# A change to a kernel

A Trainium2 kernel in raw Bass. Each change is traced through the code before it is run; then its result is given, and at the end why.

## The inputs

From the reference program:

~~~python
kernel_name = 'mk_flamingo_gated_d2_seqx_r4_29f782'
~~~

The reference program's inputs, by name, type and shape:

~~~text
x: float32 [8, 256, 256]
ctx_1024: float32 [8, 77, 256]
mask_1x1xSxS2_bk1: bool [1, 1, 256, 77]
g_xattn: float32 [2]
g_ffn: float32 [2]
L0_xattn_Wq: float32 [256, 256]
L0_xattn_bq: float32 [256]
L0_xattn_Wk: float32 [256, 256]
L0_xattn_bk: float32 [256]
L0_xattn_Wv: float32 [256, 256]
L0_xattn_bv: float32 [256]
L0_xattn_Wp: float32 [256, 256]
L0_xattn_bp: float32 [256]
L0_ffn_input_patterns: float32 [2048, 256]
L0_ffn_process_input_weights: float32 [1024, 2048]
L0_ffn_process_values: float32 [1024, 128]
L0_ffn_output_input_weights: float32 [2048, 128]
L0_ffn_output_patterns: float32 [2048, 256]
L1_xattn_Wq: float32 [256, 256]
L1_xattn_bq: float32 [256]
L1_xattn_Wk: float32 [256, 256]
L1_xattn_bk: float32 [256]
L1_xattn_Wv: float32 [256, 256]
L1_xattn_bv: float32 [256]
L1_xattn_Wo: float32 [256, 256]
L1_xattn_bo: float32 [256]
L1_ffn_gate_w: float32 [16, 256]
L1_ffn_Wg: float32 [16, 512, 256]
L1_ffn_Wu: float32 [16, 512, 256]
L1_ffn_Wd: float32 [16, 256, 512]
L1_ffn_Ws_g: float32 [512, 256]
L1_ffn_Ws_u: float32 [512, 256]
L1_ffn_Ws_d: float32 [256, 512]
~~~

## The kernel

This version passes the check below. Parts that the changes do not touch are left out, as marked.

~~~python
from contextlib import ExitStack
import concourse.bass as bass
from concourse import mybir
from concourse.alu_op_type import AluOpType as ALU
ACT = mybir.ActivationFunctionType
AX = mybir.AxisListType.X
F32 = mybir.dt.float32
BF16 = mybir.dt.bfloat16
F32R = mybir.dt.float32r
U16 = mybir.dt.uint16
U8 = mybir.dt.uint8
U32 = mybir.dt.uint32
I32 = mybir.dt.int32
P = 128
B, S, D = 8, 256, 256
T = B * S
DC = D // P
H, HD, SK = 16, 16, 77
NG, GH = 3, 6
GR = GH * HD
KB = B * SK
NI, NP_, NO, DV = 2048, 1024, 2048, 128
TOP_I, TOP_P, TOP_O = NI // 8, NP_ // 8, NO // 8
E, F, CAP = 16, 512, 32
FC = F // P
EPS = 1e-5
MASKED = -float(2.0 ** 100)
C_ID, C_ONE, C_TRI, C_PAR, C_PW, C_DIG, C_SEL, C_IOTA, C_HM, C_PERM, C_GATE, C_END = (
    0, 128, 256, 384, 448, 452, 468, 476, 508, 514, 610, 614)
RADIX, DIGITS = 16, 4
def flamingo_kernel(nc, x_d, ctx_d, gates_d, mask_d, maskT_d, const_d, kone_d,
                    ropeA_d, ropeB_d, attn_d, pat_d, piw_d,
                    pv_d, oiw_d, op_d, gate_d, wg_d, wu_d, wd_d, sg_d, su_d, sd_d, out_d):
    with ExitStack() as ctx:
        def sem(name):
            return ctx.enter_context(nc.semaphore(name))
        starts = {}
        def rounded(name, where, at, cols):
            t = nc.alloc_sbuf_tensor_at(name, [P, cols], F32R, offset=starts[where] + 4 * at)
            return t[:, :]
        def region(name, cols):
            whole = ctx.enter_context(nc.sbuf_tensor(name, [P, cols], F32))
            starts[name] = nc.sbuf_base - 4 * cols
            at = [0]
            def take(n, start=None):
                lo = at[0] if start is None else start
                at[0] = lo + n
                assert at[0] <= cols, (name, at[0], cols)
                return whole[:, lo:lo + n]
            def used(multiple):
                at[0] = -(-at[0] // multiple) * multiple
                return at[0]
# ... lines 53 to 68 left out
        ident, onesf = cst[:, C_ID:C_ONE], cst[:, C_ONE:C_TRI]
        par = cst[:, C_PAR:C_PW].rearrange("p (a m) -> p a m", a=2)
        pw, digit = cst[:, C_PW:C_DIG], cst[:, C_DIG:C_SEL]
        sel8, iota = cst[:, C_SEL:C_IOTA], cst[:, C_IOTA:C_HM]
# ... lines 73 to 86 left out
        TK_AT = keep_used(8)
# ... lines 88 to 106 left out
        big, _ = region("big", 19456)
# ... lines 108 to 111 left out
        XT = big(E * DC * S, 2048).rearrange("p (e c t) -> p e c t", e=E, c=DC)
        EO = big(4 * B * D, 0).rearrange("p (g b d) -> p g b d", g=4, b=B)
        xn_all = big(T // P * D, 10240).rearrange("p (t d) -> p t d", d=D)
        vp, _ = region("vp", 8192)
        V = vp(B * D).rearrange("p (b d) -> p b d", b=B)
        Vpad = vp(2 * H * 32).rearrange("p (s h m) -> p s h m", s=2, h=H)
        PT_AT = B * D + 2 * H * 32
        PT = vp(H * S, PT_AT).rearrange("p (h q) -> p h q", h=H)
        mpad_s = vp(2 * NG * P)
        mpad = mpad_s.rearrange("p (t g m) -> p t g m", t=2, g=NG)
        GWT = vp(B * 4 * S, 0).rearrange("p (b g t) -> p b g t", b=B, g=4)
        PAT_AT = 9576
# ... lines 124 to 143 left out
        WCOLS = 2 * DC * F + FC * D
# ... lines 145 to 151 left out
        SHARED = 2
        KEEP_X, KEEP_XN = T // P * D, T // P * D + DC * T
        hhi_s, hlo_s = rounded("hhi_s", "big", 6144, 2048), rounded("hlo_s", "big", 8192, 2048)
# ... lines 155 to 157 left out
        ghi = ctx.enter_context(nc.sbuf_tensor("ghi", [P, DC * E], F32R))[:, :]
        glo = ctx.enter_context(nc.sbuf_tensor("glo", [P, DC * E], F32R))[:, :]
        eo = [a.rearrange("p (t d) -> p t d", t=2) for a in (xnT_b_s, wpad_s)]
        G = [rounded(f"G{j}", "keep", at, 1024).rearrange("p (t n) -> p t n", t=2)
             for j, at in enumerate((KEEP_XN, KEEP_X))]
        nhi = [rounded(f"nhi{j}", "big", 14336 + 1024 * j, 512).rearrange("p (t d) -> p t d", t=2) for j in range(2)]
        nlo = [rounded(f"nlo{j}", "big", 14848 + 1024 * j, 512).rearrange("p (t d) -> p t d", t=2) for j in range(2)]
        GW = [xnT_s[:, 1024 * j:1024 * j + 1024].rearrange("p (t n) -> p t n", t=2) for j in (1, 2)]
        logT = anyv[0:E, :]
        probs, sc2_s, work, posm = (tk[:, 256 * j:256 * j + 256] for j in range(4))
        sc2 = sc2_s.rearrange("p (t m) -> p t m", t=2)
        posT = wpad_s[:, 0:256].rearrange("p (t m) -> p t m", t=2)
        cum = wpad_s[:, 256:512]
        ps = ctx.enter_context(nc.psum_tensor("ps", [P, 8, 512], F32))
        ps_all = ps[:, :, :]
        PIECES = [bass.ds(1024 * j, 1024) for j in range(3)]
# ... lines 174 to 181 left out
        hval_done, hhi_done = sem("hval_done"), sem("hhi_done")
# ... lines 183 to 209 left out
        op_ps, op_copied, op_rows, x2_done = sem("op_ps"), sem("op_copied"), sem("op_rows"), sem("x2_done")
        nhi_done, nlo_done = sem("nhi_done"), sem("nlo_done")
        logT_ps, logT_done = sem("logT_ps"), sem("logT_done")
        rt_dve, rt_pe, rt_act = sem("rt_dve"), sem("rt_pe"), sem("rt_act")
        g_done, gw_done, disp_ps, disp_done = sem("g_done"), sem("gw_done"), sem("disp_ps"), sem("disp_done")
        gwt_ps, gwt_done = sem("gwt_ps"), sem("gwt_done")
        gu_ps, gelu_done, h_done, down_ps, down_done = (sem("gu_ps"), sem("gelu_done"), sem("h_done"),
                                                        sem("down_ps"), sem("down_done"))
        comb_ps, y_done = sem("comb_ps"), sem("y_done")
        block = ctx.enter_context(nc.Block())
        def bslice(b):
            return bass.ds(b * S, S)
        def ktslice(b):
            return bass.ds(b * SK, SK)
        def tiles(b):
            return bass.ds(b * 2, 2)
        def q_bank(g):
            return ps[0:GR, (5, 5, 2)[g], S * (g % 2):S * (g % 2) + S]
        EARLY = 4
        def steps(eng, layer, step):
            for b in range(2):
                step(8 * layer + b, b, b, b == 0, False, True)
            with eng.Fori(1, B // 2 - 1) as t:
                for j in range(2):
                    b = t * 2 + j
                    step(b + 8 * layer, b, j, False, False, True)
            for b in range(B - 2, B):
                step(8 * layer + b, b, b % 2, False, b == B - 1, False)
        @block.sync
        def _(sp):
            x_t = x_d.rearrange("(t p) d -> p t d", p=P)
            sp.dma_start(cst[:, 0:C_GATE], const_d).then_inc(const_in, 16)
            sp.dma_start(gates, gates_d).then_inc(const_in, 16)
            sp.dma_start(awt, attn_d[0, :, 0:2694]).then_inc(attn_in, 16)
            sp.dma_start(ctxT, ctx_d).then_inc(attn_in, 16)
            sp.dma_start(x_sb[:, 0:4, :], x_t[:, 0:4, :]).then_inc(x_in, 16)
            for s in range(2):
# ... lines 247 to 270 left out
            def load_expert(x, slot):
                for piece, d in zip(PIECES, (wg_d, wu_d, wd_d)):
                    sp.dma_start(raw[slot][:, piece], d[x]).then_inc(ew_in[slot], 16)
# ... lines 274 to 280 left out
            def expert_traffic(t, q, load):
                if load:
                    sp.wait_ge(gu_split, t * 8 + (2 * q + 4))
                    sp.wait_ge(d_split, t * 4 + (q + 2))
                    load_expert(t * 4 + (q + 3), (q + 1) % 2)
                sp.wait_ge(down_done, t * 4 + (B + q + 1))
                for g in range(4):
                    sp.dma_start(EO[32 * q:32 * q + 32, t, g::4, :], eo[q % 2][32 * g:32 * g + 32]
                                 ).then_inc(eo_moved[q % 2], 16)
# ... lines 290 to 300 left out
        def _(pool):
# ... lines 302 to 308 left out
            def inv_std(n):
                pool.wait_ge(mv_done, n * 2 + 2)
                pool.tensor_tensor(veps, mv[:, :, 1], eps, ALU.add).then_inc(veps_done, 1)
                pool.wait_ge(veps_done, n + 1)
                pool.tensor_tensor(rstd, veps, mhalf, ALU.pow).then_inc(rstd_done, 1)
            def inv_std_second(i, b):
                pool.wait_ge(fmv_done, i + 1)
                if not (isinstance(i, int) and i == 0):
                    pool.wait_ge(frstd_done, i)
                pool.tensor_tensor(fveps, fmv[:, tiles(b), 1], eps, ALU.add).then_inc(fveps_done, 1)
                pool.wait_ge(fveps_done, i + 1)
                pool.tensor_tensor(frstd[:, tiles(b)], fveps, mhalf, ALU.pow).then_inc(frstd_done, 1)
# ... lines 321 to 333 left out
            def rotary_a(b):
                pool.wait_ge(q_out_done, b * NG + NG * (B + 1))
                pool.tensor_tensor(qrot[0:GR], qraw[0:GR], ropeA[0:GR].unsqueeze(1).to_broadcast([GR, NG, S]),
                                   ALU.mult).then_inc(q_mulA, 1)
# ... lines 338 to 369 left out
                def step(i, b, s, first, last, ahead, layer=layer):
                    if last:
                        return
                    pool.wait_ge(rowmax_ps, i * 2 + 2)
                    block_keys(b + 1, 1 - s)
                    if ahead:
                        inv_std(i + 2)
                    if layer == 1:
                        rotary_a(b + 1)
                    if not first:
                        inv_std_second(i - 1, b - 1)
# ... lines 381 to 387 left out
            for b in range(B):
                pool.wait_ge(nhi_done, b + 1)
                pool.tensor_tensor(nlo[b % 2], xn_all[:, 2 * b:2 * b + 2, :], nhi[b % 2], ALU.subtract
                                   ).then_inc(nlo_done, 1)
            def low_parts(t, q):
                x, slot = t * 4 + q, q % 2
                pool.wait_ge(t_hi, x + 1)
                pool.tensor_tensor(tlo[slot], XT[:, bass.ds(x, 1), :, :].rearrange("p o c t -> p (o c t)"),
                                   thi[slot], ALU.subtract).then_inc(t_split, 1)
                pool.wait_ge(d_hi, x + 1)
                pool.tensor_tensor(wlo[slot][:, PIECES[2]], raw[slot][:, PIECES[2]], whi[slot][:, PIECES[2]],
                                   ALU.subtract).then_inc(d_split, 1)
# ... lines 400 to 403 left out
        def _(act):
            act.wait_ge(const_in, 32)
            act.activation(tg, gates, ACT.Tanh).then_inc(tanh_done, 1)
            def copy_xt(n, out, bank=2):
                act.wait_ge(xt_ps, n + 1)
                act.activation(out, ps[:, bank, :].rearrange("p (c t) -> p c t", c=DC), ACT.Copy
                               ).then_inc(xt_done, 1)
            def q_out(i, s, layer, groups):
                if layer == 0:
                    act.wait_ge(bqs_done, 1)
                for g in groups:
                    act.wait_ge(q_ps, i * NG + (1 if g == 2 else NG))
                    if layer == 0:
                        ins = act.activation(qT[0:GR, s, g, :], q_bank(g), ACT.Identity, bias=bqs[0:GR, g:g + 1],
                                             scale=-0.25)
                    else:
                        ins = act.activation(qraw[0:GR, g, :], q_bank(g), ACT.Identity, bias=bq[0:GR, g:g + 1],
                                             scale=1.0)
                    ins.then_inc(q_out_done, 1)
            def round_q(i, s, layer):
                if layer == 0:
                    act.wait_ge(q_out_done, i * NG + NG)
                else:
                    act.wait_ge(q_done, i - (B - 1))
                act.activation(qr[0:GR], qT[0:GR, s], ACT.Copy).then_inc(qr_done, 1)
            def keys_out(layer, to, done):
                for j in range(6):
                    g, nh = divmod(j, 2)
                    act.wait_ge(k_ps, 6 * layer + j + 1)
                    act.activation(to[0:GR, g, 308 * nh:308 * nh + 308], ps[0:GR, 1 + j, 0:308], ACT.Identity,
                                   bias=bk[0:GR, g:g + 1], scale=1.0).then_inc(done, 1)
            def values_out(j):
                act.wait_ge(v_ps, B + j + 1)
                act.activation(V[0:SK, 2 * j:2 * j + 2, :], ps[0:SK, 0, :].rearrange("p (b d) -> p b d", b=2),
                               ACT.Copy).then_inc(v_raw, 1)
            for layer in range(2):
                if layer == 0:
# ... lines 441 to 445 left out
                def step(i, b, s, first, last, ahead, layer=layer):
# ... lines 447 to 456 left out
                    for k in range(4):
# ... lines 458 to 462 left out
                        if last and layer == 1 and k < 3:
                            act.wait_ge(sw_in, 48)
                            act.activation(whi[SHARED][:, PIECES[k]], raw[1][:, PIECES[k]], ACT.Copy
                                           ).then_inc(sw_hi, 1)
                    if not last:
                        round_q(i + 1, 1 - s, layer)
                    elif layer == 1:
                        act.wait_ge(gate_in, 16)
                        act.activation(ghi, gate.rearrange("p c e -> p (c e)"), ACT.Copy).then_inc(gate_hi, 1)
                steps(act, layer, step)
                if layer == 1:
# ... lines 474 to 478 left out
                with act.Fori(0, 4) as t:
                    for u in range(4):
                        for g in range(4):
                            ch = t * 4 + u
                            act.wait_ge(ia_ps, t * 16 + (4 * u + g + 1))
                            for h in range(2):
                                part = ps[:, 3 + g, S * h:S * h + S]
                                ins = act.activation(part, part, ACT.Gelu,
                                                     accum_out=acts[:, bass.ds(ch * 8 + (2 * g + h), 1)])
                            ins.then_inc(ia_done[g], 1)
# ... lines 489 to 492 left out
                act.wait_ge(pr_ps, 1)
                act.activation(pcp, ps[:, 2:4, :].rearrange("p a n -> p (a n)"), ACT.Copy).then_inc(pr_copied, 1)
                act.wait_ge(pr_cols, 1)
                act.activation(acts[:, 0:64], ps[:, 4, 0:64], ACT.Gelu).then_inc(pa_done, 1)
                for j in range(6):
                    g, nh = divmod(j, 2)
                    act.wait_ge(k_perm, j + 1)
                    act.activation(kT[0:GR, g, 308 * nh:308 * nh + 308], ps[0:GR, 1 + j, 0:308], ACT.Copy
                                   ).then_inc(k_swap, 1)
                for j in range(2, 4):
# ... lines 503 to 507 left out
                act.wait_ge(op_ps, 1)
                act.activation(outp, ps[:, 5, 0:D], ACT.Copy).then_inc(op_copied, 1)
            def gelu_half(u, f):
                act.wait_ge(gu_ps, u * 2 + (f + 1))
                act.activation(hgl[:, f, :], ps[:, 2 * f, :], ACT.Gelu).then_inc(gelu_done, 1)
            for b in range(B):
                copy_xt(24 + b, xhi[:, :, bslice(b)], bank=6)
                if b > 0:
                    gelu_half((b - 1) // 2, (b - 1) % 2)
                act.wait_ge(logT_ps, b + 1)
                act.activation(logT, ps[0:E, 7, 0:S], ACT.Copy).then_inc(logT_done, 1)
            gelu_half(3, 1)
            act.wait_ge(rt_dve, 2)
            act.activation(probs, probs, ACT.Exp).then_inc(rt_act, 1)
            def round_weights(slot, piece):
                act.activation(whi[slot][:, PIECES[piece]], raw[slot][:, PIECES[piece]], ACT.Copy
                               ).then_inc(d_hi if piece == 2 else gu_hi, 1)
            def round_tokens(x, slot):
                act.activation(thi[slot], XT[:, bass.ds(x, 1), :, :].rearrange("p o c t -> p (o c t)"), ACT.Copy
                               ).then_inc(t_hi, 1)
            for h in range(8, 16):
                gelu_half(h // 2, h % 2)
                if h == 10:
                    act.wait_ge(ew_in[0], 48)
                if h in (10, 12, 14):
                    round_weights(0, (h - 10) // 2)
            def round_norms(b):
                if b >= 2:
                    act.wait_ge(disp_ps, DC * (b - 1))
                act.activation(nhi[b % 2], xn_all[:, 2 * b:2 * b + 2, :], ACT.Copy).then_inc(nhi_done, 1)
            round_norms(0)
            round_norms(1)
            for b in range(B):
                lo = 4 * (b % 2)
                for c in range(DC):
                    act.wait_ge(disp_ps, DC * b + c + 1)
                    act.activation(XT[:, :, c, 32 * b:32 * b + 32],
                                   ps[:, lo + c, :].rearrange("p (e s) -> p e s", e=E), ACT.Copy).then_inc(disp_done, 1)
                if b == B - 1:
                    act.wait_ge(disp_done, DC * B)
                    round_tokens(0, 0)
                act.wait_ge(gwt_ps, b + 1)
                act.activation(GWT[:, b].rearrange("p g t -> p (g t)"),
                               ps[:, lo + 2:lo + 4, :].rearrange("p a n -> p (a n)"), ACT.Copy
                               ).then_inc(gwt_done, 1)
                if b + 2 < B:
                    round_norms(b + 2)
            def expert_out(u, s, reused):
                act.wait_ge(down_ps, u + 1)
                if reused is not None:
                    act.wait_ge(eo_moved[s], reused)
                act.activation(eo[s], ps[:, 4 + s, :].rearrange("p (t d) -> p t d", t=2), ACT.Copy
                               ).then_inc(down_done, 1)
            def four_experts(t, first, last):
                for q in range(4):
                    u = t * 4 + (B + q)
                    slot = (q + 1) % 2
                    more = not (last and q == 3)
                    if more:
                        round_tokens(t * 4 + (q + 1), slot)
                        act.wait_ge(ew_in[slot], t * 96 + 48 * ((q + 1) // 2 + 1))
                        round_weights(slot, 0)
                    gelu_half(u, 0)
                    if more:
                        round_weights(slot, 1)
                    if not (first and q == 0):
                        expert_out(u - 1, (q - 1) % 2, None if first and q < 3 else t * 128 + 64 * ((q - 1) // 2))
                    if more:
                        round_weights(slot, 2)
                    gelu_half(u, 1)
# ... lines 578 to 583 left out
        def _(pe):
            def mm(out, lhsT, rhs, start=True, stop=True):
                return pe.matmul(out, lhsT, rhs, start=start, stop=stop, skip_group_check=True)
            def transpose_xn(n, src, bank=2):
                pe.wait_ge(xn_done, n * 2 + 2)
                for c in range(DC):
                    for t in range(2):
                        at = (c * 2 + t) * P
                        ins = pe.transpose(ps[:, bank, at:at + P], src[:, t, P * c:P * c + P], ident)
                ins.then_inc(xt_ps, 1)
            def project_q(g):
                for c in range(DC):
                    ins = mm(q_bank(g), wq[:, c, g, :], xnT_b[:, c, :], c == 0, c == DC - 1)
                ins.then_inc(q_ps, 1)
            def swap_pairs(b):
                pe.wait_ge(q_out_done, b * NG + NG * (B + 1))
                for g in range(NG):
                    ins = mm(ps[0:GR, 1 + g // 2, S * (g % 2):S * (g % 2) + S], perm[0:GR, :], qraw[0:GR, g, :])
                ins.then_inc(q_perm, 1)
            def project_out(i):
                pe.wait_ge(attn_done, i * 2 + 2)
                for t in range(2):
                    for c in range(DC):
                        ins = mm(ps[:, 0, D * t:D * t + D], attnT[:, c, P * t:P * t + P], wp[:, c, :],
                                 c == 0, c == DC - 1)
                ins.then_inc(proj_ps, 1)
            def project_keys(layer, j):
                g, nh = divmod(j, 2)
                for c in range(DC):
                    ins = mm(ps[0:GR, 1 + j, 0:308], wk[:, c, g, :], ctxT[:, c, 308 * nh:308 * nh + 308],
                             c == 0, c == DC - 1)
                ins.then_inc(k_ps, 1)
            pe.wait_ge(const_in, 32)
            for layer in range(2):
# ... lines 618 to 621 left out
                def project_values():
                    for b in range(B):
                        bank = 7 if b % 2 == 0 else 0
                        if b >= 2:
                            pe.wait_ge(v_done, 8 * layer + b - 1)
                        for c in range(DC):
                            ins = mm(ps[0:SK, bank, 0:D], ctxT[:, c, SK * b:SK * b + SK], wv[:, c, :],
                                     c == 0, c == DC - 1)
                        ins.then_inc(v_ps, 1)
# ... lines 631 to 641 left out
                if layer == 1:
                    swap_pairs(0)
                pe.wait_ge(v_done, B if layer == 0 else B + B // 2)
                pe.wait_ge(prepared, 6)
                pe.wait_ge(kone_in, 32)
# ... lines 647 to 649 left out
                    def row_scores(t):
                        for g in range(NG):
                            bank = (3, 4, 5)[g] if t == 0 else (6, 7, 1)[g]
                            out = ps[:, bank, 0:GH * SK]
                            ins = mm(out, qr[0:GR, g, P * t:P * t + P],
                                     kbr[0:GR, GH * g:GH * g + GH, :].rearrange("p h k -> p (h k)"),
                                     True, layer == 0)
                            if layer == 1:
                                ins = mm(out.rearrange("p (h k) -> p h k", k=SK), ident_b,
                                         maskb[:, t, 0:SK].unsqueeze(1).to_broadcast([P, GH, SK]), False, True)
                        ins.then_inc(rowmax_ps, 1)
# ... lines 661 to 685 left out
                    def key_scores(k):
                        for m in range(4):
                            h = 4 * k + m
                            out = ps[0:SK, 3 + 2 * (k % 2) + m // 2, S * (m % 2):S * (m % 2) + S]
                            ins = mm(out, kbd[:, s, h, :], qT[:, s, h // GH, :], True, layer == 0)
                            if layer == 1:
                                ins = mm(out, ident_b[:, 0:SK], maskTb, False, True)
                        ins.then_inc(score_ps, 1)
                    def weigh_values(c):
                        bank = 7 if c == 0 else 0
                        for den in range(2):
                            for a in range(2):
                                for j in range(4):
                                    h = 8 * c + 2 * j + a
                                    lhsT = par[:, a, :] if den else Vpad[:, s, h, :]
                                    ins = mm(ps[32 * j:32 * j + 32, bank, S * den:S * den + S], lhsT, PT[:, h, :],
                                             a == 0, a == 1)
                        ins.then_inc(pv_ps, 1)
# ... lines 704 to 753 left out
                def keys(j):
                    if j == 0:
                        pe.wait_ge(attn_in, 48)
                    project_keys(1, j)
                def swapped_keys(j):
                    g, nh = divmod(j, 2)
                    pe.wait_ge(k_raw, j + 1)
                    mm(ps[0:GR, 1 + j, 0:308], perm[0:GR, :], kraw[0:GR, g, 308 * nh:308 * nh + 308]
                       ).then_inc(k_perm, 1)
                def values(j):
                    if j > 0:
                        pe.wait_ge(v_raw, j)
                    for h in range(2):
                        for c in range(DC):
                            at = SK * (2 * j + h)
                            ins = mm(ps[0:SK, 0, D * h:D * h + D], ctxT[:, c, at:at + SK], wv[:, c, :],
                                     c == 0, c == DC - 1)
                    ins.then_inc(v_ps, 1)
                def seen_keys(_):
                    pe.wait_ge(prepared, 6)
                    pe.wait_ge(v_raw, 4)
                    mm(ps[:, 0, 0:S], ones_b[0:SK, :], seen[0:SK, :]).then_inc(any_ps, 1)
                def top_k(j, chunks, between):
                    n, base = 8 * chunks, (0, 36, 71)[j]
                    def count(first, more):
                        for quarter in range(4):
                            pe.wait_ge(tk_cnt, first + quarter)
                            if more and quarter == 0:
                                mm(ps[:, 7, 0:P], ones_b, cntb.unsqueeze(1).to_broadcast([P, RADIX, 8]), True, False)
                            for c in range(quarter * chunks // 4, (quarter + 1) * chunks // 4):
                                ins = mm(ps[:, 7, 0:P], ones_b, reached[:, c, :], c == 0 and not more, c == chunks - 1)
                        ins.then_inc(tk_tot, 1)
# ... lines 786 to 813 left out
                pe.wait_ge(sm_dve, 1)
                pe.transpose(ps[0:8, 6, 0:P], pmax, ident).then_inc(sm_pe, 1)
                pe.wait_ge(sm_dve, 3)
                mm(ps[:, 6, 128:136], onesf[0:8, :], mxd[0:8, :]).then_inc(sm_pe, 1)
# ... lines 818 to 835 left out
                for b in range(B):
                    if b >= 2:
                        pe.wait_ge(x2_done, b - 1)
                    mm(ps[:, 1 + b % 2, 0:D], sel8[:, b:b + 1].to_broadcast([P, P]), outp).then_inc(op_rows, 1)
            def split_products(out, w, x, first, last):
                for j, (lhsT, rhs) in enumerate(((w[0], x[0]), (w[0], x[1]), (w[1], x[0]))):
                    ins = mm(out, lhsT, rhs, first and j == 0, last and j == 2)
                return ins
            def gate_up(u, f, slot, tokens, first=False):
                if not first:
                    pe.wait_ge(h_done, u * 2 + (f - 1))
                for m in range(2):
                    for a in range(2):
                        for c in range(DC):
                            at = 1024 * m + F * c + P * (2 * f + a)
                            ins = split_products(ps[:, 2 * f + m, S * a:S * a + S],
                                                 (whi[slot][:, at:at + P], wlo[slot][:, at:at + P]), tokens(c),
                                                 c == 0, c == DC - 1)
                ins.then_inc(gu_ps, 1)
            def down(u, s, slot, h, first=False):
                pe.wait_ge(h_done, u * 2 + 2)
                if not first:
                    pe.wait_ge(down_done, u)
                for t in range(2):
                    for f in range(FC):
                        at, row = 2048 + D * f, 1024 * s + S * f + P * t
                        ins = split_products(ps[:, 4 + s, D * t:D * t + D],
                                             (h[0][:, row:row + P], h[1][:, row:row + P]),
                                             (whi[slot][:, at:at + D], wlo[slot][:, at:at + D]), f == 0, f == FC - 1)
                ins.then_inc(down_ps, 1)
            def shared_half(h):
                u, f = h // 2, h % 2
                gate_up(u, f, SHARED, lambda c: (xhi[:, c, S * u:S * u + S], xlo[:, c, S * u:S * u + S]), u == 0)
                if f == 0 and u > 0:
                    down(u - 1, (u - 1) % 2, SHARED, (hhi_s, hlo_s), u == 1)
            def logits_to_rows(b):
                pe.wait_ge(logT_done, b + 1)
                for t in range(2):
                    at = 256 + E * (2 * b + t)
                    ins = pe.transpose(ps[:, 7, at:at + E], logT[:, P * t:P * t + P], ident[0:E, 0:E])
                return ins
            pe.wait_ge(gate_split, 1)
            pe.wait_ge(x_done, 2 * B)
            for b in range(B):
                if b > 0:
                    pe.wait_ge(xlo_done, B + b)
                    transpose_xn(24 + b, xn_all[:, 2 * b:2 * b + 2, :], bank=6)
                if b == 1:
                    pe.wait_ge(sw_split, 3)
# ... lines 885 to 892 left out
                                         c == 0, c == DC - 1)
                ins.then_inc(logT_ps, 1)
            shared_half(7)
            logits_to_rows(B - 1).then_inc(rt_pe, 1)
            shared_half(8)
            shared_half(9)
            pe.wait_ge(rt_dve, 5)
            for t in range(2):
                ins = pe.transpose(ps[:, 7, P * t:P * t + P], sc2[:, t, :], ident)
            ins.then_inc(rt_pe, 1)
            for h in range(10, 13):
                shared_half(h)
            pe.wait_ge(rt_dve, 18)
            for t in range(2):
                ins = pe.transpose(ps[:, 7, P * t:P * t + P], posm[:, P * t:P * t + P], ident)
            ins.then_inc(rt_pe, 1)
            for h in range(13, 16):
                shared_half(h)
            down(B - 1, 1, SHARED, (hhi_s, hlo_s))
            for b in range(B):
                lo = 4 * (b % 2)
                pe.wait_ge(g_done, 2 * b + 2)
                if b == 0:
                    pe.wait_ge(h_done, 2 * B)
                elif b == 1:
                    pe.wait_ge(down_done, B)
                else:
                    pe.wait_ge(disp_done, DC * (b - 1))
                pe.wait_ge(nlo_done, b + 1)
                for c in range(DC):
                    for t in range(2):
                        for part in (nhi, nlo):
                            ins = mm(ps[:, lo + c, :], part[b % 2][:, t, P * c:P * c + P], G[b % 2][:, t, :],
                                     t == 0 and part is nhi, t == 1 and part is nlo)
                    ins.then_inc(disp_ps, 1)
                pe.wait_ge(gw_done, 2 * b + 2)
                if b >= 2:
                    pe.wait_ge(gwt_done, b - 1)
                for g in range(4):
                    for t in range(2):
                        at = S * (g % 2) + P * t
                        ins = pe.transpose(ps[:, lo + 2 + g // 2, at:at + P], GW[b % 2][:, t, P * g:P * g + P], ident)
                ins.then_inc(gwt_ps, 1)
            pe.wait_ge(disp_done, DC * B)
            pe.wait_ge(gwt_done, B - 1)
            def four_experts(t, first):
                for q in range(4):
                    s = q % 2
                    u = t * 4 + (B + q)
                    pe.wait_ge(gu_split, t * 8 + (2 * q + 2))
                    pe.wait_ge(t_split, t * 4 + (q + 1))
                    def tokens(c, s=s):
                        return thi[s][:, S * c:S * c + S], tlo[s][:, S * c:S * c + S]
                    gate_up(u, 0, s, tokens)
                    if not (first and q == 0):
                        pe.wait_ge(d_split, t * 4 + q)
                        down(u - 1, 1 - s, 1 - s, (hhi_e, hlo_e))
                    gate_up(u, 1, s, tokens)
            four_experts(0, True)
            with pe.Fori(1, E // 4) as t:
                four_experts(t, False)
            pe.wait_ge(d_split, E)
            down(B + E - 1, 1, 1, (hhi_e, hlo_e))
            def combine(b, groups):
                for t in range(2):
                    for g in groups:
                        ins = mm(ps[:, (6 + b) % 8, D * t:D * t + D], GWT[:, b, g, P * t:P * t + P], EO[:, g, b, :],
                                 g == 0 and t == 0, g == 3 and t == 1)
                if 3 in groups:
                    ins.then_inc(comb_ps, 1)
            for s in range(2):
                pe.wait_ge(eo_moved[s], 64 * 3 * E // 8)
            pe.wait_ge(h_done, 2 * (B + E))
            for b in range(4):
                combine(b, range(3))
            for s in range(2):
# ... lines 969 to 975 left out
        def _(dve):
            dve.wait_ge(const_in, 32)
            dve.tensor_copy(ones_b, onesf).then_inc(prepared, 1)
            dve.tensor_copy(tri_b, cst[:, C_TRI:C_PAR]).then_inc(prepared, 1)
            dve.tensor_copy(ident_b, ident).then_inc(prepared, 1)
            def stats(n, b):
                for t in range(2):
                    dve.bn_stats(bn[:, t, :], x_sb[:, b * 2 + t, :]).then_inc(stat_done, 1)
                dve.wait_ge(stat_done, n * 2 + 2)
                dve.memset(scrap, 0.0)
                for t in range(2):
                    dve.bn_aggr(mv[:, t, :], bn[:, t, :]).then_inc(mv_done, 1)
            def normalise(i, b, out):
                dve.wait_ge(rstd_done, i + 1)
                for t in range(2):
                    dve.tensor_scalar(out[:, t, :], x_sb[:, b * 2 + t, :], mv[:, t, 0:1], rstd[:, t:t + 1],
                                      ALU.subtract, ALU.mult).then_inc(xn_done, 1)
            def stats_second(i, b):
                dve.wait_ge(x_done, i + 1)
                dve.memset(scrap, 0.0)
                for t in range(2):
                    dve.bn_stats(fbn[:, t, :], x_sb[:, b * 2 + t, :]).then_inc(fstat_done, 1)
                dve.wait_ge(fstat_done, i * 2 + 2)
                dve.memset(scrap, 0.0)
                for t in range(2):
                    dve.bn_aggr(fag[:, t, :], fbn[:, t, :]).then_inc(faggr_done, 1)
                dve.wait_ge(faggr_done, i * 2 + 2)
                dve.tensor_copy(fmv[:, tiles(b), :], fag).then_inc(fmv_done, 1)
            def normalise_second(i, b, out):
                dve.wait_ge(frstd_done, i + 1)
                for t in range(2):
                    dve.tensor_scalar(out[:, t, :], x_sb[:, 2 * b + t, :], fmv[:, 2 * b + t, 0:1],
                                      frstd[:, 2 * b + t:2 * b + t + 1], ALU.subtract, ALU.mult).then_inc(xn_done, 1)
            def low_part(n, b, bank):
                dve.wait_ge(xt_done, n + 1)
                dve.tensor_tensor(xlo[:, :, S * b:S * b + S], ps[:, bank, :].rearrange("p (c t) -> p c t", c=DC),
                                  xhi[:, :, S * b:S * b + S], ALU.subtract).then_inc(xlo_done, 1)
            def add_projection(i, b, layer):
                dve.wait_ge(proj_ps, i + 1)
                dve.tensor_tensor(ytmp.rearrange("p (t d) -> p t d", t=2),
                                  ps[:, 0, :].rearrange("p (t d) -> p t d", t=2),
                                  bp.unsqueeze(1).to_broadcast([P, 2, D]), ALU.add).then_inc(bias_done, 1)
                dve.wait_ge(bias_done, i + 1)
                xt = x_sb[:, tiles(b), :]
                dve.scalar_tensor_tensor(out=xt, in0=ytmp.rearrange("p (t d) -> p t d", t=2),
                                         scalar=tg[:, layer:layer + 1], in1=xt, op0=ALU.mult, op1=ALU.add
                                         ).then_inc(x_done, 1)
            def rotary_b(i, b, s):
                dve.wait_ge(q_perm, b + 1)
                dve.tensor_tensor(qT[0:GR, s], ps_all[0:GR, 1:3, :].rearrange("p a n -> p (a n)")[:, 0:NG * S]
                                  .rearrange("p (g q) -> p g q", g=NG),
                                  ropeB[0:GR].unsqueeze(1).to_broadcast([GR, NG, S]), ALU.mult).then_inc(q_mulB, 1)
                dve.wait_ge(q_mulA, b + 1)
                dve.wait_ge(q_mulB, b + 1)
                dve.tensor_tensor(qT[0:GR, s], qT[0:GR, s], qrot[0:GR], ALU.add).then_inc(q_done, 1)
            for layer in range(2):
# ... lines 1032 to 1055 left out
                    def row_max(t, banks):
                        lo, g0 = banks
                        k = NG if t == 0 else (2 if g0 == 0 else 1)
                        src = ps[:, lo:lo + k, 0:GH * SK].rearrange("p g (h k) -> p g h k", k=SK)
                        return dve.tensor_reduce(mpad[:, t, g0:g0 + k, GR:GR + GH], src, AX, ALU.max, negate=True)
# ... lines 1061 to 1120 left out
                def split_patterns(t, s, free):
                    dve.wait_ge(pat_in[s], t * 16 + 16)
                    if not free:
                        dve.wait_ge(ia_ps, t * 16 + (8 * s - 8))
                    dve.tensor_copy(phi[:, s], pat[:, s]).then_inc(phi_done, 1)
                    dve.wait_ge(phi_done, t * 2 + (s + 1))
                    dve.tensor_tensor(plo[:, s], pat[:, s], phi[:, s], ALU.subtract).then_inc(pat_split, 1)
# ... lines 1128 to 1133 left out
                def link(ins):
                    count[0] += 1
                    ins.then_inc(tk_step, 1)
                    dve.wait_ge(tk_step, count[0])
# ... lines 1138 to 1141 left out
                    def per_batch(a):
                        return a.unsqueeze(1).to_broadcast([P, chunks, 8])
                    def chunked(a):
                        return a.rearrange("p (c b) -> p c b", b=8)
                    def sum_chunks(src):
                        with nc.allow_low_precision(reason="counts up to 16 are exact in bfloat16"):
                            dve.tensor_reduce(cntb, src.rearrange("p (c b) -> p b c", b=8), AX, ALU.add
                                              ).then_inc(tk_cnt, 1)
# ... lines 1150 to 1208 left out
                dve.wait_ge(sm_dve, 2)
                dve.tensor_scalar(mxd[0:8, :], ident[0:8, 0:8], mx8[0:8, 0:1], None, ALU.mult).then_inc(sm_dve, 1)
                dve.wait_ge(sm_pe, 2)
                g64, s64 = gtm[:, 0:64].rearrange(chunk8, b=8), selm[:, 0:64].rearrange(chunk8, b=8)
# ... lines 1213 to 1223 left out
                dve.wait_ge(sm_dve, 8)
                dve.tensor_tensor(s64, s64, rs8.unsqueeze(1).to_broadcast([P, 8, 8]), ALU.mult).then_inc(sm_dve, 1)
                dve.wait_ge(agg_ps, 1)
                dve.tensor_copy(aggT, ps[:, 5, 0:8]).then_inc(agg_done, 1)
# ... lines 1228 to 1244 left out
            for b in range(B):
                if b >= EARLY:
                    normalise_second(B + b, b, xn_all[:, 2 * b:2 * b + 2, :])
                if b == EARLY:
                    low_part(25, 1, 6)
            def gated(u, s, f, h, after):
                at = 1024 * s + 512 * f
                dve.wait_ge(gelu_done, u * 2 + (f + 1))
                if after:
                    dve.wait_ge(h_done, u * 2 + f)
                dve.tensor_tensor(hval, hgl[:, f, :], ps[:, 2 * f + 1, :], ALU.mult).then_inc(hval_done, 1)
                dve.wait_ge(hval_done, u * 2 + (f + 1))
                dve.tensor_copy(h[0][:, at:at + 512], hval).then_inc(hhi_done, 1)
                dve.wait_ge(hhi_done, u * 2 + (f + 1))
                dve.tensor_tensor(h[1][:, at:at + 512], hval, h[0][:, at:at + 512], ALU.subtract).then_inc(h_done, 1)
            def add_shared(u):
                dve.wait_ge(down_ps, u + 1)
                xt = x_sb[:, 2 * u:2 * u + 2, :]
                dve.scalar_tensor_tensor(out=xt, in0=ps[:, 4 + u % 2, :].rearrange("p (t d) -> p t d", t=2),
                                         scalar=tg[:, 3:4], in1=xt, op0=ALU.mult, op1=ALU.add
                                         ).then_inc(down_done, 1)
            def shared_half(h):
                gated(h // 2, h // 2 % 2, h % 2, (hhi_s, hlo_s), h > 0)
                if h % 2 == 0 and h > 0:
                    add_shared(h // 2 - 1)
            def low_weights(x, slot, piece):
                dve.wait_ge(gu_hi, x * 2 + (piece + 1))
                dve.tensor_tensor(wlo[slot][:, PIECES[piece]], raw[slot][:, PIECES[piece]],
                                  whi[slot][:, PIECES[piece]], ALU.subtract).then_inc(gu_split, 1)
# ... lines 1274 to 1278 left out
            def route(ins):
                count[0] += 1
                ins.then_inc(rt_dve, 1)
                dve.wait_ge(rt_dve, count[0])
# ... lines 1283 to 1286 left out
            route(dve.tensor_reduce(cols, logits, AX, ALU.max))
            route(dve.tensor_tensor(pr3, logits, cols.unsqueeze(2).to_broadcast([P, 16, E]), ALU.subtract))
            dve.wait_ge(rt_act, 1)
            route(dve.tensor_reduce(cols, pr3, AX, ALU.add))
            route(dve.reciprocal(cum[:, 16:32], cols))
            route(dve.tensor_tensor(sc2.rearrange("p t (b e) -> p b t e", b=B),
                                    probs.rearrange("p (b t e) -> p b t e", b=B, t=2),
                                    cum[:, 16:32].rearrange("p (b t) -> p b t", t=2).unsqueeze(3)
                                    .to_broadcast([P, B, 2, E]), ALU.mult))
            shared_half(8)
            shared_half(9)
            dve.wait_ge(rt_pe, 2)
            route(dve.tensor_copy(work, ps[:, 7, 0:S]))
            for j in range(CAP // 8):
                route(dve.max(mx8, work))
                route(dve.match_replace(work, mx8, work, -1.0))
                if j == 1:
                    shared_half(10)
            shared_half(11)
            route(dve.tensor_scalar(work, work, 0.0, None, ALU.is_lt))
            route(dve.memset(probs, 1.0))
            route(dve.tensor_tensor_scan(cum, probs, work, 0.0, ALU.mult, ALU.add))
            route(dve.tensor_tensor(posm, cum, work, ALU.mult))
            shared_half(12)
            dve.wait_ge(rt_pe, 3)
            route(dve.tensor_copy(posT, ps[:, 7, 0:S].rearrange("p (t m) -> p t m", t=2)))
            for h in range(13, 16):
                shared_half(h)
                if h < 15:
                    low_weights(0, 0, h - 13)
            add_shared(B - 1)
            dve.wait_ge(gu_ps, 2 * B)
            for b in range(B):
                s = b % 2
                for t in range(2):
                    if b >= 2:
                        dve.wait_ge(disp_ps, DC * (b - 1))
                        dve.wait_ge(gw_done, 2 * (b - 1))
                    dve.tensor_tensor(G[s][:, t].rearrange("p (e s) -> p e s", e=E),
                                      iota.unsqueeze(1).to_broadcast([P, E, 32]),
                                      posT[:, t, E * b:E * b + E].unsqueeze(2).to_broadcast([P, E, 32]), ALU.is_equal
                                      ).then_inc(g_done, 1)
                for t in range(2):
                    dve.wait_ge(g_done, 2 * b + t + 1)
                    if b >= 2:
                        dve.wait_ge(gwt_ps, b - 1)
                    dve.tensor_tensor(GW[s][:, t].rearrange("p (e s) -> p e s", e=E),
                                      G[s][:, t].rearrange("p (e s) -> p e s", e=E),
                                      sc2[:, t, E * b:E * b + E].unsqueeze(2).to_broadcast([P, E, 32]), ALU.mult
                                      ).then_inc(gw_done, 1)
            def two_experts(t, last):
                for s in range(2):
                    for f in range(2):
                        if not (last and s == 1):
                            low_weights(t * 2 + (s + 1), 1 - s, f)
                        gated(t * 2 + (B + s), s, f, (hhi_e, hlo_e), True)
            with dve.Fori(0, E // 2 - 1) as t:
                two_experts(t, False)
            two_experts(E // 2 - 1, True)
            for b in range(B):
# ... lines 1347 to 1350 left out
def kernel(**inputs):
# ... lines 1352 to 1356 left out
    def halves(w):
        return np.ascontiguousarray(w.reshape(DC, P, -1).transpose(1, 0, 2))
    def grouped(w):
        return np.pad(w, ((0, 0), (0, NG * GR - D)))
    def attention(wq, bq, wk, bk, wv, bv, wo, bo):
        cols = [halves(grouped(wq.T)).reshape(P, -1), halves(grouped(wk.T)).reshape(P, -1),
                halves(wv.T).reshape(P, -1), halves(wo.T).reshape(P, -1),
                np.broadcast_to(bv, (P, D)), np.broadcast_to(bo, (P, D))]
        for b in (bq, bk):
            cols.append(np.pad(np.pad(b, (0, NG * GR - D)).reshape(NG, GR).T, ((0, P - GR), (0, 0))))
        return np.concatenate(cols, axis=1)
# ... lines 1368 to 1389 left out
    for r in range(GR):
        m = (r % HD) // 2
        rope_a[r] = sin[m] if r % 2 == 0 else -sin[m]
        rope_b[r] = -cos[m]
    mask = np.pad(a["mask_1x1xSxS2_bk1"].reshape(S, SK), ((0, 0), (0, 80 - SK)))
# ... lines 1395 to 1423 left out
    args = [nc.dram_tensor(k, v.shape, mybir.dt.from_np(v.dtype), kind="ExternalInput").ap()
            for k, v in arrays.items()]
    out = nc.dram_tensor("out_x", [T, D], F32, kind="ExternalOutput").ap()
# ... lines 1427 to 1430 left out
~~~

## The check

Each version is built for the chip and then run in the instruction-level simulator with its race detector on. The run must end, and the outputs must be finite and agree with the reference within bounds. A version can fail by a data race, a semaphore race, a deadlock, NaN or inf, wrong values, a read of memory that it has not written, or a refusal by the build. The simulator fills memory that was never written with NaN and refuses most reads of bytes that still belong to an earlier tile.

## Change 1, to the kernel above

~~~diff
--- before.py
+++ after.py
@@ -225,6 +225,7 @@
             return bass.ds(b * 2, 2)
         def q_bank(g):
             return ps[0:GR, (5, 5, 2)[g], S * (g % 2):S * (g % 2) + S]
+        DISPATCH_AT, COMBINE_AT = (6, 4), (0, 2)
         EARLY = 4
         def steps(eng, layer, step):
             for b in range(2):
@@ -525,30 +526,30 @@
             def round_tokens(x, slot):
                 act.activation(thi[slot], XT[:, bass.ds(x, 1), :, :].rearrange("p o c t -> p (o c t)"), ACT.Copy
                                ).then_inc(t_hi, 1)
+            def round_norms(b):
+                if b >= 2:
+                    act.wait_ge(disp_ps, DC * (b - 1))
+                act.activation(nhi[b % 2], xn_all[:, 2 * b:2 * b + 2, :], ACT.Copy).then_inc(nhi_done, 1)
             for h in range(8, 16):
                 gelu_half(h // 2, h % 2)
+                if h in (11, 13):
+                    round_norms((h - 11) // 2)
                 if h == 10:
                     act.wait_ge(ew_in[0], 48)
                 if h in (10, 12, 14):
                     round_weights(0, (h - 10) // 2)
-            def round_norms(b):
-                if b >= 2:
-                    act.wait_ge(disp_ps, DC * (b - 1))
-                act.activation(nhi[b % 2], xn_all[:, 2 * b:2 * b + 2, :], ACT.Copy).then_inc(nhi_done, 1)
-            round_norms(0)
-            round_norms(1)
             for b in range(B):
-                lo = 4 * (b % 2)
+                d_at, c_at = DISPATCH_AT[b % 2], COMBINE_AT[b % 2]
                 for c in range(DC):
                     act.wait_ge(disp_ps, DC * b + c + 1)
                     act.activation(XT[:, :, c, 32 * b:32 * b + 32],
-                                   ps[:, lo + c, :].rearrange("p (e s) -> p e s", e=E), ACT.Copy).then_inc(disp_done, 1)
+                                   ps[:, d_at + c, :].rearrange("p (e s) -> p e s", e=E), ACT.Copy).then_inc(disp_done, 1)
                 if b == B - 1:
                     act.wait_ge(disp_done, DC * B)
                     round_tokens(0, 0)
                 act.wait_ge(gwt_ps, b + 1)
                 act.activation(GWT[:, b].rearrange("p g t -> p (g t)"),
-                               ps[:, lo + 2:lo + 4, :].rearrange("p a n -> p (a n)"), ACT.Copy
+                               ps[:, c_at:c_at + 2, :].rearrange("p a n -> p (a n)"), ACT.Copy
                                ).then_inc(gwt_done, 1)
                 if b + 2 < B:
                     round_norms(b + 2)
@@ -908,30 +909,29 @@
             ins.then_inc(rt_pe, 1)
             for h in range(13, 16):
                 shared_half(h)
-            down(B - 1, 1, SHARED, (hhi_s, hlo_s))
             for b in range(B):
-                lo = 4 * (b % 2)
+                d_at, c_at = DISPATCH_AT[b % 2], COMBINE_AT[b % 2]
                 pe.wait_ge(g_done, 2 * b + 2)
-                if b == 0:
-                    pe.wait_ge(h_done, 2 * B)
-                elif b == 1:
+                pe.wait_ge(nlo_done, b + 1)
+                if b == 1:
                     pe.wait_ge(down_done, B)
-                else:
+                elif b > 1:
                     pe.wait_ge(disp_done, DC * (b - 1))
-                pe.wait_ge(nlo_done, b + 1)
                 for c in range(DC):
                     for t in range(2):
                         for part in (nhi, nlo):
-                            ins = mm(ps[:, lo + c, :], part[b % 2][:, t, P * c:P * c + P], G[b % 2][:, t, :],
+                            ins = mm(ps[:, d_at + c, :], part[b % 2][:, t, P * c:P * c + P], G[b % 2][:, t, :],
                                      t == 0 and part is nhi, t == 1 and part is nlo)
                     ins.then_inc(disp_ps, 1)
+                if b == 0:
+                    down(B - 1, 1, SHARED, (hhi_s, hlo_s))
                 pe.wait_ge(gw_done, 2 * b + 2)
                 if b >= 2:
                     pe.wait_ge(gwt_done, b - 1)
                 for g in range(4):
                     for t in range(2):
                         at = S * (g % 2) + P * t
-                        ins = pe.transpose(ps[:, lo + 2 + g // 2, at:at + P], GW[b % 2][:, t, P * g:P * g + P], ident)
+                        ins = pe.transpose(ps[:, c_at + g // 2, at:at + P], GW[b % 2][:, t, P * g:P * g + P], ident)
                 ins.then_inc(gwt_ps, 1)
             pe.wait_ge(disp_done, DC * B)
             pe.wait_ge(gwt_done, B - 1)
@@ -947,6 +947,8 @@
                     if not (first and q == 0):
                         pe.wait_ge(d_split, t * 4 + q)
                         down(u - 1, 1 - s, 1 - s, (hhi_e, hlo_e))
+                    elif q == 0:
+                        pe.wait_ge(gwt_done, B)
                     gate_up(u, 1, s, tokens)
             four_experts(0, True)
             with pe.Fori(1, E // 4) as t:
@@ -1310,22 +1312,27 @@
             shared_half(12)
             dve.wait_ge(rt_pe, 3)
             route(dve.tensor_copy(posT, ps[:, 7, 0:S].rearrange("p (t m) -> p t m", t=2)))
+            def slots_one_hot(b):
+                for t in range(2):
+                    if b >= 2:
+                        dve.wait_ge(disp_ps, DC * (b - 1))
+                        dve.wait_ge(gw_done, 2 * (b - 1))
+                    dve.tensor_tensor(G[b % 2][:, t].rearrange("p (e s) -> p e s", e=E),
+                                      iota.unsqueeze(1).to_broadcast([P, E, 32]),
+                                      posT[:, t, E * b:E * b + E].unsqueeze(2).to_broadcast([P, E, 32]), ALU.is_equal
+                                      ).then_inc(g_done, 1)
             for h in range(13, 16):
                 shared_half(h)
                 if h < 15:
                     low_weights(0, 0, h - 13)
+                if h == 13:
+                    slots_one_hot(0)
+            dve.wait_ge(gu_ps, 2 * B)
             add_shared(B - 1)
-            dve.wait_ge(gu_ps, 2 * B)
             for b in range(B):
                 s = b % 2
-                for t in range(2):
-                    if b >= 2:
-                        dve.wait_ge(disp_ps, DC * (b - 1))
-                        dve.wait_ge(gw_done, 2 * (b - 1))
-                    dve.tensor_tensor(G[s][:, t].rearrange("p (e s) -> p e s", e=E),
-                                      iota.unsqueeze(1).to_broadcast([P, E, 32]),
-                                      posT[:, t, E * b:E * b + E].unsqueeze(2).to_broadcast([P, E, 32]), ALU.is_equal
-                                      ).then_inc(g_done, 1)
+                if b > 0:
+                    slots_one_hot(b)
                 for t in range(2):
                     dve.wait_ge(g_done, 2 * b + t + 1)
                     if b >= 2:
~~~

### Trace

**1. The hunks in order.**
- A new constant `DISPATCH_AT, COMBINE_AT = (6, 4), (0, 2)` picks PSUM banks.
- ACT: `round_norms(0)` and `round_norms(1)` move into the `h in range(8, 16)` loop at h = 11 and 13. They touch `nhi[0]`, `nhi[1]`, `xn_all` and `nhi_done`.
- ACT: the dispatch copies read banks 6,7 (b even) or 4,5 (b odd) into `XT`. The `GWT` copies read banks 0,1 or 2,3.
- PE: `down(B - 1, ...)` moves from before the dispatch loop to after the b = 0 dispatch matmuls. The `h_done` 16 wait at the top of b = 0 goes. `nlo_done` is waited for earlier.
- PE: the dispatch and transpose banks change as above. `four_experts(0, True)` gains `pe.wait_ge(gwt_done, B)` before `gate_up(u, 1, ...)`.
- DVE: `slots_one_hot(0)` runs after h = 13. `gu_ps` 2B is waited for before `add_shared(B - 1)` instead of after it. The remaining one-hots stay in the b loop.

**2. Dispatch banks at b = 0.** Banks 6 and 7 are written by `mm(ps[:, d_at + c, :], ...)`. Is bank 7 still being read? The last visible reader is `route(dve.tensor_copy(posT, ps[:, 7, 0:S]...))`, and `route` waits for its completion. Only then does DVE issue `slots_one_hot(0)`, whose two increments meet `pe.wait_ge(g_done, 2 * b + 2)` = 2. Bank 7 is closed. Bank 6 is last filled by `transpose_xn(24 + b, ..., bank=6)` at b = 7. ACT copies it into `xhi`, and `low_part` waits `xt_done` before reading it. The exact PE wait for the last low part is in left-out lines, so bank 6 stays without a finding.

**3. Dispatch banks at b = 1, 2 and 7.** b = 1 uses 4,5 after `down_done` >= 8. That is the count after `add_shared(7)`, which reads bank 5; bank 4 was read by the earlier `add_shared(6)`. b = 2 uses 6,7 after `disp_done` >= 2, both ACT copies of b = 0. b = 7 uses 4,5 after `disp_done` >= 12, which covers b = 5. These bank reuses are ordered.

**4. Combine banks.** b = 0 transposes go to banks 0,1, which held `gate_up(7, 0)`. The removed `h_done` 2B wait is replaced before this point by `down(7)`, which begins with `pe.wait_ge(h_done, u * 2 + 2)` = 16. The gelu read of bank 0 is inside that chain through `gelu_done`. b = 1 uses 2,3 under the same 16. b = 2 waits `gwt_done` >= 1, and b = 7 waits >= 6. After the loop PE waits `gwt_done` 7, so banks 0,1 of b = 6 are free for expert half 0. The new `gwt_done` 8 precedes half 1, which writes banks 2,3. The bank map holds.

**5. Early G[0].** It is 1024 columns at `KEEP_XN` = 4096 + 4096 = 8192 of `keep`. Could shared halves 14 and 15 still read there? The placement of `xhi` and `xlo` is left out. If one starts there in `(c t)` order, columns 0..1023 hold c = 0 tokens of u = 0..3, and halves 14 and 15 read only `S * u` = 1792 upwards. After `gated(6, 1)`, halves 0..13 are complete on PE through `gelu_done`. No fault is shown by the printed lines.

**6. Early nhi.** `nhi[0]` is `big` 14336..14847 and `nhi[1]` is 15360..15871. `xn_all` ends at 10240 + 4096 = 14336, so source and destination are apart. `XT` ends at 10240. Pool's `nlo` is still ordered by `nhi_done`. What else may lie at 14336 is partly left out, so nothing is claimed.

**7. Removed order around `down(7)`.** Which bytes does the consumer of the b = 0 dispatch write? ACT waits `disp_ps` >= 1 and writes `XT[:, :, 0, 0:32]`. `XT = big(E * DC * S, 2048)` has 16·2·256 = 8192 columns, so it spans `big` 2048..10239. `hhi_s` is `rounded("hhi_s", "big", 6144, 2048)`, spanning 6144..8191, and `hlo_s` spans 8192..10239. Both lie inside `XT`.

**8. Addresses by hand.** `down(7, s=1)` reads `row = 1024 * s + S * f + P * t`, rows 1024..2047. In `hhi_s` that is `big` 7168..8191, and in `hlo_s` 9216..10239. The b = 0, c = 0 copy writes 32 columns at 2048 + 512e for every e. For e = 10 that is 7168..7199, the first columns of the `hhi_s` row that `down(7)` reads at f = 0, t = 0. For e = 14 it is 9216..9247, in `hlo_s`.

**9. Is there any wait between the two?** Before the change, `down(7)` preceded the dispatch matmuls on PE. The Trainium skill's TensorE page says matmuls complete in program order, so `disp_ps` 1 implied that `down(7)` had finished reading. Now PE issues four c = 0 matmuls, increments `disp_ps` to 1, issues c = 1 and increments to 2, and only then enters `down(7)`. ACT's sole wait before its first `XT` write is `act.wait_ge(disp_ps, DC * b + c + 1)` = 1. It does not wait for `down_ps` 8 or `down_done` 8. PE has no wait on `disp_done` before `down(7)` either. The write and the reads are unordered.

**10. The producer side as well.** `gated(7, 1)` on DVE writes `h[0][:, 1536:2048]` and `h[1]` likewise, at `big` 7680..8191 and 9728..10239. ACT writes e = 11 at 7680..7711 on `disp_ps` 1. The b = 0 dispatch now needs only `g_done` 2 (given after h = 13) and `nlo_done` 1, not `h_done` 16. ACT's previous work, `gelu_half(7, 1)`, precedes that DVE work, so DVE may still be storing `hhi_s` and `hlo_s`. ACT and DVE are unordered writers of the same bytes. If ACT comes first, `XT` loses token values; if it comes after, `down(7)` reads tokens as hidden activations.

**11. The remaining DVE move.** `gu_ps` 16 now precedes `add_shared(7)`. PE has issued `shared_half(15)` before this loop, so the wait is met without help from DVE's later work. The GW writes still follow it. For progress at b = 0, PE needs `g_done` 2, given before h = 14, and `nlo_done` 1, given from `nhi_done` at h = 11. `down(7)` needs `h_done` 16 and `down_done` 7, from `shared_half(15)` and `add_shared(6)`. No cycle appears.

**12. Weighing.** Banks, counts and progress hold where they are visible. The fault is the SBUF overlay: ACT's first `XT` copies against the `hhi_s`/`hlo_s` reads of `down(7)` and the last DVE stores. It needs no rare schedule to be unordered, because no semaphore path exists at all. Wrong values would be a consequence of the same conflict. The forecast is a data race reported over `big` 7168..10239.

Verdict before the run: it fails with a data race (chance of passing: 3 in 100).

### Result

The version failed with a data race.

~~~text
RaceCondition: Single-core race (core 0)
WRITE(big) without proper synchronization with prior op READ(hhi_s_61) which is DVE instruction #800, but this WRITE is only synchronized with DVE instructions through #797.
Prior Instruction I-7732 : DVE TensorTensor wait:S[hhi_done]>=15 out=[dt.float32r@hlo_s_62_set+1024:[[2048, 128], [1, 512]]] in=[dt.float32@att_set+10240:[[10968, 128], [1, 512]], dt.float32r@hhi_s_61_set+1024:[[2048, 128], [1, 512]]] op=AluOpType.subtract  update:S[h_done]++1
Current Instruction I-1889 : ACT Activation wait:S[disp_ps]>=1 out=[dt.float32@big_set+2048:[[19456, 128], [512, 16], [1, 32]]] in=[dt.float32@ps_set+3072:[[4096, 128], [1, 512]], 0, 1, 0] func=ActivationFunctionType.Copy  update:S[disp_done]++1
~~~

## Trying a fix

Step 10 found it. The message's prior READ is the sibling `gated(7, 0)`: DVE #800, `hhi_done` 15, `hhi_s` from column 1024, which is `big` 7168..7679. The WRITE is ACT's first `XT` copy, at `disp_ps` 1, synchronized only through #797.

~~~diff
--- before.py
+++ after.py
@@ -541,4 +541,6 @@
             for b in range(B):
                 d_at, c_at = DISPATCH_AT[b % 2], COMBINE_AT[b % 2]
+                if b == 0:
+                    act.wait_ge(down_ps, B)
                 for c in range(DC):
                     act.wait_ge(disp_ps, DC * b + c + 1)
~~~

`down_ps` reaches 8 only after `down(7)` has read its operands, and that call waits for `h_done` 16, so both its reads and DVE's last accesses precede the first `XT` copy. No cycle arises: `down(7)` needs `gelu_half(7, 1)`, already issued on ACT, and `down_done` 7. Later `down_ps` increments come from PE in order. The remaining risk is a left-out overlay at early `nhi` or `G[0]`. Chance of passing: 88 in 100.

The patched version passed the check.

The run confirms that holding ACT's first `XT` copy until `down_ps` 8 closes the race and brings no deadlock; the patched version was not run on a chip. The patch cures the fault. It gives up the overlap of the b = 0 `XT` copies with `down(7)`, but the b = 0 dispatch matmuls still come before `down(7)`. The forecast's overlay risk at early `nhi` or `G[0]` was a guess at left-out lines, and no fault showed there.

## Why change 1 failed

A write has to be ordered after every earlier read and write of the bytes that it overwrites, on whichever engine they ran. Previously PE waited `h_done` 16 and ran `down(B - 1, ...)` before any dispatch matmul, so `disp_ps` 1 covered every use of `hhi_s` and `hlo_s`. After the change, the last `h_done` value that PE had waited for was 14, in `gate_up(7, 1)`, which leaves half 14 open as well as half 15. The rule comes from the message, the overlay from the code. The Trainium skill's architecture page calls unsynchronised concurrent access to the same memory a real hazard; a chip could corrupt these values (not run).

The trace in hindsight. The trace's forecast was right. Steps 7 to 10 decided it. Step 10 named `gated(7, 1)`, while the message reports the same gap one half sooner; the read that it names, `big` 7168..7679, contains the columns 7168..7199 that step 8 had computed for e = 10. The end of step 10 is too sure: a copy that lands after DVE's stores harms `down(7)` only if it also lands before the read of those columns. The PE reads in step 9 are unordered through the same lines, and the patched version orders them too. Steps 2, 5 and 6 left doubts resting on left-out lines: the last low part in bank 6, the place of `xhi` and `xlo`, and what lies at `big` 14336. The simulator pass of the patched version raised none of these; it settles nothing about the chip.

To carry over. When a consumer is moved behind work that signals another engine, list every buffer overlaid on the consumer's inputs. Check that the signalled engine's first write there is still ordered after the consumer and its producers, not only after the moved-up work.
